# A change to a kernel

A Trainium2 kernel in Tile. Each change is traced through the code before it is run; then its result is given, and at the end why.

## The inputs

From the reference program:

~~~python
kernel_name = 'mk_xattn_seq_d2_seqx_r4_999e5a'
~~~

The reference program's inputs, by name, type and shape:

~~~text
x: float32 [1, 2048, 256]
ctx_768: float32 [1, 1601, 192]
L0_xattn_W_proj: float32 [192, 256]
L0_xattn_b_proj: float32 [256]
L0_xattn_g_state: float32 [256]
L0_xattn_beta_state: float32 [256]
L0_xattn_g_input: float32 [256]
L0_xattn_beta_input: float32 [256]
L0_xattn_g_out: float32 [256]
L0_xattn_beta_out: float32 [256]
L0_xattn_W_u: float32 [512, 256]
L0_xattn_b_u: float32 [256]
L0_xattn_W_r: float32 [512, 256]
L0_xattn_b_r: float32 [256]
L0_xattn_W_n: float32 [512, 256]
L0_xattn_b_n: float32 [256]
L1_xattn_ln1_g: float32 [256]
L1_xattn_ln1_b: float32 [256]
L1_xattn_ln2_g: float32 [256]
L1_xattn_ln2_b: float32 [256]
L1_xattn_ln3_g: float32 [256]
L1_xattn_ln3_b: float32 [256]
L1_xattn_sa_wq: float32 [256, 256]
L1_xattn_sa_bq: float32 [256]
L1_xattn_sa_wk: float32 [256, 256]
L1_xattn_sa_bk: float32 [256]
L1_xattn_sa_wv: float32 [256, 256]
L1_xattn_sa_bv: float32 [256]
L1_xattn_sa_wo: float32 [256, 256]
L1_xattn_sa_bo: float32 [256]
L1_xattn_ca_wq: float32 [256, 256]
L1_xattn_ca_bq: float32 [256]
L1_xattn_ca_wk: float32 [256, 192]
L1_xattn_ca_bk: float32 [256]
L1_xattn_ca_wv: float32 [256, 192]
L1_xattn_ca_bv: float32 [256]
L1_xattn_ca_wo: float32 [256, 256]
L1_xattn_ca_bo: float32 [256]
L1_xattn_mlp_w1: float32 [1024, 256]
L1_xattn_mlp_b1: float32 [1024]
L1_xattn_mlp_w2: float32 [256, 1024]
L1_xattn_mlp_b2: float32 [256]
~~~

## The kernel

This version passes the check below.

~~~python
import itertools
from collections import deque
from contextlib import ExitStack
import concourse.bass as bass
import concourse.tile as tile
from concourse import mybir
from concourse._compat import with_exitstack
from concourse.masks import make_identity
F32 = mybir.dt.float32
AF = mybir.ActivationFunctionType
ALU = mybir.AluOpType
AX = mybir.AxisListType
PSUM = bass.MemoryType.PSUM
P = 128
S = 2048
D = 256
L = 1601
C = 192
CK = 96
HEADS = 16
HD = 16
HP = 32
G = 4
DP = HEADS * HP
FF = 1024
NT = S // P
QB = 512
NQB = S // QB
EPS = 1e-5
_COLS = {}
_n = 0
for _name, _w in (
    ("b_proj", 2), ("g_state", 2), ("beta_state", 2), ("g_input", 2), ("beta_input", 2), ("b_r", 2),
    ("ln1_g", 2), ("ln1_b", 2), ("ln2_g", 2), ("ln2_b", 2), ("ln3_g", 2), ("ln3_b", 2),
    ("sa_bq", 4), ("sa_bk", 4), ("ca_bq", 4), ("ca_bk", 4), ("mlp_b1", 8),
):
    _COLS[_name] = (_n, _w)
    _n += _w
NCOLS = _n
_ROWS = {}
_n = 0
for _name, _w in (
    ("b_proj", D), ("b_u", D), ("b_n", D), ("g_out", D), ("beta_out", D),
    ("sa_bv", DP), ("sa_bo", D), ("ca_bv", DP), ("ca_bo", D), ("mlp_b2", D),
):
    _ROWS[_name] = (_n, _w)
    _n += _w
NROWS = _n
def chunks(n, step):
    return [(i, min(step, n - i)) for i in range(0, n, step)]
def even_blocks(n, parts):
    out, at = [], 0
    for i in range(parts):
        w = n // parts + (i < n % parts)
        out.append((at, w))
        at += w
    return out
@with_exitstack
def xattn_kernel(
    ctx: ExitStack,
    tc: tile.TileContext,
    x, xT, ctxT, cols, rows,
    w_proj, w_u, w_r, w_n,
    sa_wq, sa_wk, sa_wv, sa_wo,
    ca_wq, ca_wk, ca_wv, ca_wo,
    mlp_w1, mlp_w2,
    out,
):
    nc = tc.nc
    const = ctx.enter_context(tc.tile_pool(name="const", bufs=1))
    small = ctx.enter_context(tc.tile_pool(name="small", bufs=2))
    w_prep = tc.alloc_tile_pool(name="w_prep", bufs=1, side="right")
    ctx_sb = w_prep.tile([CK, 2, L], F32, name="ctx_sb")
    w_proj_sb = w_prep.tile([CK, 2, D], F32, name="w_proj_sb")
    nc.sync.dma_start(w_proj_sb, w_proj.rearrange("(c p) n -> p c n", p=CK))
    for c in range(2):
        nc.sync.dma_start(ctx_sb[:, c, :], ctxT[c * CK : (c + 1) * CK, :])
    cols_sb = const.tile([P, NCOLS], F32, name="cols_sb")
    nc.scalar.dma_start(cols_sb, cols)
    first_rows = _ROWS["sa_bv"][0]
    rows_sb = const.tile([P, NROWS - first_rows], F32, name="rows_sb")
    rows_of = {False: (rows_sb, first_rows)}
    ident = const.tile([P, P], F32, name="ident")
    make_identity(nc, ident)
    res = const.tile([P, NT, D], F32, name="res")
    def col(name, i):
        at, _ = _COLS[name]
        return cols_sb[:, at + i : at + i + 1]
    def row(name, p=P):
        at, w = _ROWS[name]
        t, base = rows_of[at < first_rows]
        return t[:p, at - base : at - base + w]
    def load_weights(pool, w, p, name):
        k, n = w.shape
        t = pool.tile([p, k // p, n], F32, name=name)
        nc.gpsimd.dma_start(t, w.rearrange("(c p) n -> p c n", p=p))
        return t
    def norm_stats(mv, src, t):
        st = small.tile([P, 6], F32, name="bn_st", bufs=4)
        nc.vector.bn_stats(st, src)
        nc.vector.bn_aggr(mv[:, t, :], st)
    def norm_rstd(mv):
        rstd = small.tile([P, NT], F32, name="rstd")
        nc.vector.tensor_scalar_add(rstd, mv[:, :, 1], EPS)
        nc.scalar.activation(rstd, rstd, AF.Sqrt)
        nc.vector.reciprocal(rstd, rstd)
        return rstd
    def normed(pool, src, mv, rstd, t):
        xn = pool.tile([P, D], F32, name="xn", bufs=3)
        nc.vector.tensor_scalar(
            xn, src, mv[:, t, 0:1], rstd[:, t : t + 1], ALU.subtract, ALU.mult
        )
        return xn
    def norm_transposed(pool, psum, src, mv, g, b, dst):
        rstd = norm_rstd(mv)
        for tb in range(NQB):
            pts = [psum.tile([P, QB], F32, name=f"ntr{c}") for c in range(2)]
            for i in range(4):
                t = tb * 4 + i
                xn = normed(pool, src[:, t, :], mv, rstd, t)
                for c in range(2):
                    nc.tensor.transpose(
                        pts[c][:, i * P : (i + 1) * P], xn[:, c * P : (c + 1) * P], ident
                    )
            for c in range(2):
                o = dst[:, c, tb * QB : (tb + 1) * QB]
                if c == 0:
                    nc.scalar.activation(o, pts[c], AF.Identity, bias=col(b, c), scale=col(g, c))
                else:
                    nc.vector.tensor_scalar(o, pts[c], col(g, c), col(b, c), ALU.mult, ALU.add)
    LC = chunks(L, P)
    with ExitStack() as l0:
        p0 = l0.enter_context(tc.tile_pool(name="p0", bufs=1))
        l0_rows = p0.tile([P, first_rows], F32, name="l0_rows")
        rows_of[True] = (l0_rows, 0)
        nc.scalar.dma_start(l0_rows, rows[:first_rows].partition_broadcast(P))
        nc.scalar.dma_start(rows_sb, rows[first_rows:].partition_broadcast(P))
        x_sb = p0.tile([P, NT, D], F32, name="x_sb")
        routed = p0.tile([P, NT, D], F32, name="routed")
        mv_r = p0.tile([P, NT, 2], F32, name="mv_r")
        mv_x = p0.tile([P, NT, 2], F32, name="mv_x")
        with ExitStack() as a:
            pa = a.enter_context(tc.tile_pool(name="pa", bufs=1))
            pw = a.enter_context(tc.tile_pool(name="pw", bufs=2))
            xT_sb = pa.tile([P, 2, S], F32, name="xT_sb")
            tokT = pa.tile([P, 2, L], F32, name="tokT")
            tok = pa.tile([P, len(LC), D], F32, name="tok")
            for c in range(2):
                nc.scalar.dma_start(xT_sb[:, c, :], xT[c * P : (c + 1) * P, :])
            for t4 in range(4):
                nc.sync.dma_start(
                    x_sb[:, t4 * 4 : (t4 + 1) * 4, :],
                    x[t4 * QB : (t4 + 1) * QB, :].rearrange("(t p) d -> p t d", p=P),
                )
            w_u_sb = load_weights(p0, w_u, P, "w_u_sb")
            w_r_sb = load_weights(p0, w_r, P, "w_r_sb")
            w_n_sb = load_weights(p0, w_n, P, "w_n_sb")
            sa_wk_sb = load_weights(w_prep, sa_wk, P, "sa_wk_sb")
            sa_wv_sb = load_weights(w_prep, sa_wv, P, "sa_wv_sb")
            ca_wk_sb = load_weights(w_prep, ca_wk, CK, "ca_wk_sb")
            ca_wv_sb = load_weights(w_prep, ca_wv, CK, "ca_wv_sb")
            with tc.tile_pool(name="ps_tok", bufs=4, space=PSUM) as ps:
                for n0, nw in even_blocks(L, 4):
                    for m in range(2):
                        pt = ps.tile([P, QB], F32, name="tok_ps")
                        for c in range(2):
                            nc.tensor.matmul(
                                pt[:, :nw],
                                w_proj_sb[:, c, m * P : (m + 1) * P],
                                ctx_sb[:, c, n0 : n0 + nw],
                                start=(c == 0),
                                stop=(c == 1),
                            )
                        nc.scalar.activation(
                            tokT[:, m, n0 : n0 + nw], pt[:, :nw], AF.Identity, bias=col("b_proj", m)
                        )
                for i, (k0, kw) in enumerate(LC):
                    pt = ps.tile([P, QB], F32, name="tok_ps")
                    for c in range(2):
                        nc.tensor.matmul(
                            pt[:kw, :D],
                            ctx_sb[:, c, k0 : k0 + kw],
                            w_proj_sb[:, c, :],
                            start=(c == 0),
                            stop=(c == 1),
                        )
                    nc.vector.tensor_add(tok[:kw, i, :], pt[:kw, :D], row("b_proj", kw))
            ps_s = a.enter_context(tc.tile_pool(name="ps_s", bufs=1, space=PSUM))
            ps_t = a.enter_context(tc.tile_pool(name="ps_t", bufs=2, space=PSUM))
            ps_r = a.enter_context(tc.tile_pool(name="ps_r", bufs=2, space=PSUM))
            def l0_scores(t):
                sc = ps_s.tile([P, 4 * QB], F32, name="l0_sc")
                for n0, nw in chunks(L, QB):
                    for c in range(2):
                        nc.tensor.matmul(
                            sc[:, n0 : n0 + nw],
                            xT_sb[:, c, t * P : (t + 1) * P],
                            tokT[:, c, n0 : n0 + nw],
                            start=(c == 0),
                            stop=(c == 1),
                        )
                nmx = small.tile([P, 1], F32, name="l0_nmx")
                nc.vector.tensor_reduce(nmx, sc[:, :L], AX.X, ALU.max, negate=True)
                nc.vector.tensor_scalar_mul(nmx, nmx, 1.0 / 16.0)
                pr = pw.tile([P, L], F32, name="l0_p")
                den = small.tile([P, 1], F32, name="l0_den")
                nc.scalar.activation(
                    pr, sc[:, :L], AF.Exp, bias=nmx, scale=1.0 / 16.0, accum_out=den
                )
                rden = small.tile([P, 1], F32, name="l0_rden")
                nc.vector.reciprocal(rden, den)
                return pr, rden
            def l0_values(t, pr, rden):
                pT = pw.tile([P, len(LC), P], F32, name="l0_pT")
                for c0, cw in chunks(len(LC), 4):
                    tp = ps_t.tile([P, 4, P], F32, name="l0_tp")
                    for i in range(cw):
                        k0, kw = LC[c0 + i]
                        nc.tensor.transpose(tp[:kw, i, :], pr[:, k0 : k0 + kw], ident)
                    full = [i for i in range(cw) if LC[c0 + i][1] == P]
                    if full:
                        if c0 % 8 == 0:
                            nc.vector.tensor_copy(pT[:, c0 : c0 + len(full), :], tp[:, : len(full), :])
                        else:
                            nc.scalar.copy(pT[:, c0 : c0 + len(full), :], tp[:, : len(full), :])
                    for i in range(len(full), cw):
                        kw = LC[c0 + i][1]
                        nc.vector.tensor_copy(pT[:kw, c0 + i, :], tp[:kw, i, :])
                rp = ps_r.tile([P, D], F32, name="l0_rp")
                for i, (k0, kw) in enumerate(LC):
                    nc.tensor.matmul(
                        rp,
                        pT[:kw, i, :],
                        tok[:kw, i, :],
                        start=(i == 0),
                        stop=(i == len(LC) - 1),
                    )
                nc.vector.tensor_scalar_mul(routed[:, t, :], rp, rden)
                norm_stats(mv_r, routed[:, t, :], t)
                norm_stats(mv_x, x_sb[:, t, :], t)
            pend = None
            for t in range(NT):
                got = l0_scores(t)
                if pend is not None:
                    l0_values(*pend)
                pend = (t, *got)
            l0_values(*pend)
        with ExitStack() as b:
            pb = b.enter_context(tc.tile_pool(name="pb", bufs=1))
            pw = b.enter_context(tc.tile_pool(name="pw2", bufs=2))
            ps_n = b.enter_context(tc.tile_pool(name="ps_n", bufs=2, space=PSUM))
            ps_g = b.enter_context(tc.tile_pool(name="ps_g", bufs=4, space=PSUM))
            ps_nT = pb.tile([P, 2, S], F32, name="ps_nT")
            in_nT = pb.tile([P, 2, S], F32, name="in_nT")
            rp_T = pb.tile([P, 2, S], F32, name="rp_T")
            mv_o = pb.tile([P, NT, 2], F32, name="mv_o")
            norm_transposed(pw, ps_n, x_sb, mv_x, "g_state", "beta_state", ps_nT)
            norm_transposed(pw, ps_n, routed, mv_r, "g_input", "beta_input", in_nT)
            def cat(first, c):
                return (first if c < 2 else in_nT)[:, c % 2, :]
            for qb in range(NQB):
                q = slice(qb * QB, (qb + 1) * QB)
                for m in range(2):
                    pr = ps_g.tile([P, QB], F32, name="gate_ps")
                    for c in range(4):
                        nc.tensor.matmul(
                            pr,
                            w_r_sb[:, c, m * P : (m + 1) * P],
                            cat(ps_nT, c)[:, q],
                            start=(c == 0),
                            stop=(c == 3),
                        )
                    r = pw.tile([P, QB], F32, name="r_sb")
                    nc.scalar.activation(r, pr, AF.Sigmoid, bias=col("b_r", m))
                    nc.vector.tensor_mul(rp_T[:, m, q], r, ps_nT[:, m, q])
            def token_gate(src, w, bias, t2, func, name):
                pg = ps_g.tile([P, 2, D], F32, name="gate_ps")
                for i in range(2):
                    t = 2 * t2 + i
                    for c in range(4):
                        nc.tensor.matmul(
                            pg[:, i, :],
                            cat(src, c)[:, t * P : (t + 1) * P],
                            w[:, c, :],
                            start=(c == 0),
                            stop=(c == 3),
                        )
                o = pw.tile([P, 2, D], F32, name=name)
                for i in range(2):
                    nc.vector.tensor_add(o[:, i, :], pg[:, i, :], row(bias))
                nc.scalar.activation(o, o, func)
                return o
            for t2 in range(NT // 2):
                xs = x_sb[:, 2 * t2 : 2 * t2 + 2, :]
                u = token_gate(ps_nT, w_u_sb, "b_u", t2, AF.Sigmoid, "u_sb")
                cand = token_gate(rp_T, w_n_sb, "b_n", t2, AF.Tanh, "cand_sb")
                nc.vector.tensor_sub(cand, cand, xs)
                nc.vector.tensor_mul(cand, cand, u)
                nc.vector.tensor_add(xs, xs, cand)
                for i in range(2):
                    norm_stats(mv_o, x_sb[:, 2 * t2 + i, :], 2 * t2 + i)
            rstd = norm_rstd(mv_o)
            for t in range(NT):
                xn = normed(pw, x_sb[:, t, :], mv_o, rstd, t)
                nc.vector.tensor_mul(xn, xn, row("g_out"))
                nc.vector.tensor_add(res[:, t, :], xn, row("beta_out"))
    def kept(ins):
        tc.keep_in_program_order(ins)
        return ins
    def mm(out_, lhsT, rhs, **kw):
        kept(nc.tensor.matmul(out_, lhsT, rhs, **kw))
    def transpose(out_, in_):
        kept(nc.tensor.transpose(out_, in_, ident))
    KCS = {"sa": chunks(S, P), "ca": chunks(L, P)}
    KBS = {"sa": even_blocks(S, 4), "ca": even_blocks(L, 4)}
    WV = HD + 1
    VW = HEADS * WV + HP - WV
    def heads(ap, w):
        return ap.rearrange("p (h w) -> p h w", w=w)
    kv_ca = ctx.enter_context(tc.tile_pool(name="kv_ca", bufs=1))
    k_ca = kv_ca.tile([P, G, L], F32, name="k_ca")
    v_ca = kv_ca.tile([P, len(KCS["ca"]), VW], F32, name="v_ca")
    ca_wq_sb = load_weights(kv_ca, ca_wq, P, "ca_wq_sb")
    ca_wo_sb = load_weights(kv_ca, ca_wo, P, "ca_wo_sb")
    sa_pool = tc.alloc_tile_pool(name="sa_pool", bufs=1)
    hT_sa = sa_pool.tile([P, 2, S], F32, name="hT_sa")
    k_sa = sa_pool.tile([P, G, S], F32, name="k_sa")
    v_sa = sa_pool.tile([P, len(KCS["sa"]), VW], F32, name="v_sa")
    sa_wq_sb = load_weights(sa_pool, sa_wq, P, "sa_wq_sb")
    sa_wo_sb = load_weights(sa_pool, sa_wo, P, "sa_wo_sb")
    nc.gpsimd.memset(v_ca, 1.0)
    nc.gpsimd.memset(v_sa, 1.0)
    kt = {"sa": k_sa, "ca": k_ca}
    vt = {"sa": v_sa, "ca": v_ca}
    wqs = {"sa": sa_wq_sb, "ca": ca_wq_sb}
    wos = {"sa": sa_wo_sb, "ca": ca_wo_sb}
    with ExitStack() as b:
        pb = b.enter_context(tc.tile_pool(name="prep", bufs=2, side="right"))
        ps = b.enter_context(tc.tile_pool(name="ps_prep", bufs=8, space=PSUM))
        mv = pb.tile([P, NT, 2], F32, name="mv_sa", bufs=1)
        for t in range(NT):
            norm_stats(mv, res[:, t, :], t)
        rstd = norm_rstd(mv)
        def bank():
            return ps.tile([P, QB], F32, name="prep_ps")
        def k_block(pre, w, src, g, n0, nw):
            pk = bank()
            for c in range(2):
                nc.tensor.matmul(
                    pk[:, :nw],
                    w[:, c, g * P : (g + 1) * P],
                    src[:, c, n0 : n0 + nw],
                    start=(c == 0),
                    stop=(c == 1),
                )
            nc.scalar.activation(
                kt[pre][:, g, n0 : n0 + nw], pk[:, :nw], AF.Identity, bias=col(f"{pre}_bk", g)
            )
        def v_block(pre, w, src, ci):
            k0, kw = KCS[pre][ci]
            pv = bank()
            for c in range(2):
                nc.tensor.matmul(
                    pv[:kw, :D],
                    src[:, c, k0 : k0 + kw],
                    heads(w[:, c, :], HP)[:, :, :HD],
                    start=(c == 0),
                    stop=(c == 1),
                )
            nc.vector.tensor_add(
                heads(vt[pre][:kw, ci, : HEADS * WV], WV)[:, :, :HD],
                heads(pv[:kw, :D], HD),
                heads(row(f"{pre}_bv", kw), HP)[:, :, :HD],
            )
        for tb in range(NQB):
            pts = [bank() for _ in range(2)]
            for i in range(4):
                t = tb * 4 + i
                xn = normed(pb, res[:, t, :], mv, rstd, t)
                for c in range(2):
                    nc.tensor.transpose(
                        pts[c][:, i * P : (i + 1) * P], xn[:, c * P : (c + 1) * P], ident
                    )
                nc.gpsimd.tensor_add(res[:, t, :], res[:, t, :], row("sa_bo"))
            o = hT_sa[:, :, tb * QB : (tb + 1) * QB]
            nc.scalar.activation(
                o[:, 0, :], pts[0], AF.Identity, bias=col("ln1_b", 0), scale=col("ln1_g", 0)
            )
            nc.vector.tensor_scalar(
                o[:, 1, :], pts[1], col("ln1_g", 1), col("ln1_b", 1), ALU.mult, ALU.add
            )
            for g in range(G):
                k_block("sa", sa_wk_sb, hT_sa, g, tb * QB, QB)
            for ci in range(4 * tb, 4 * tb + 4):
                v_block("sa", sa_wv_sb, hT_sa, ci)
        for n0, nw in KBS["ca"]:
            for g in range(G):
                k_block("ca", ca_wk_sb, ctx_sb, g, n0, nw)
        for ci in range(len(KCS["ca"])):
            v_block("ca", ca_wv_sb, ctx_sb, ci)
    w_prep.release()
    work = ctx.enter_context(tc.tile_pool(name="work", bufs=2, side="right"))
    ps_sc = ctx.enter_context(tc.tile_pool(name="ps_sc", bufs=2, space=PSUM))
    ps_mx = ctx.enter_context(tc.tile_pool(name="ps_mx", bufs=3, space=PSUM))
    ps_av = ctx.enter_context(tc.tile_pool(name="ps_av", bufs=1, space=PSUM))
    ons, shs = [], []
    for i in range(2):
        on = work.tile([P, QB // HP, HP], F32, name=f"on{i}", bufs=1)
        nc.gpsimd.memset(on, 0.0)
        ons.append(on)
        sh = work.tile([P, HP], F32, name=f"sh{i}", bufs=1)
        nc.gpsimd.memset(sh, 0.0)
        shs.append(sh)
    def bank():
        return ps_mx.tile([P, QB], F32, name="mx")
    ITEMS = [
        (pre, qb, g)
        for pre, qb in (
            ("sa", 0), ("sa", 1), ("ca", 0), ("sa", 2), ("ca", 1), ("sa", 3), ("ca", 2), ("ca", 3),
        )
        for g in range(G)
    ]
    START = []
    for pre, _, _ in ITEMS:
        START.append(START[-1][0] + START[-1][1] if START else 0)
        START[-1] = (START[-1], len(KCS[pre]))
    NU = START[-1][0] + START[-1][1]
    LEAD = 3
    qas, mxps, oTs, hTs = {}, {}, {}, {"sa": {}, "ca": {}}
    at = {}
    def later(u, step):
        at.setdefault(min(u, NU), []).append(step)
    def q_project(n):
        pre, qb, g = ITEMS[n]
        src = hT_sa[:, :, qb * QB : (qb + 1) * QB] if pre == "sa" else hTs["ca"][qb]
        pq = bank()
        for c in range(2):
            mm(pq, wqs[pre][:, c, g * P : (g + 1) * P], src[:, c, :], start=(c == 0), stop=(c == 1))
        qas[n] = work.tile([P, QB], F32, name="qa", bufs=3)
        mxps[n] = work.tile([P, 4, 4, 4], F32, name="mxp", bufs=3)
        kept(nc.scalar.activation(qas[n], pq, AF.Identity, bias=col(f"{pre}_bq", g)))
    def mx_pair(n, qt, kb, pr):
        pre, qb, g = ITEMS[n]
        k0, kw = KBS[pre][kb]
        for j in (2 * pr, 2 * pr + 1):
            r = slice(j * HP, (j + 1) * HP)
            mx = bank()
            mm(
                mx[:, :kw],
                qas[n][r, qt * P : (qt + 1) * P],
                kt[pre][r, g, k0 : k0 + kw],
                start=True,
                stop=True,
            )
            kept(nc.vector.tensor_reduce(mxps[n][:, j, qt, kb : kb + 1], mx[:, :kw], AX.X, ALU.max))
    def mx_finish(n):
        sh = shs[n % 2]
        kept(
            nc.vector.tensor_reduce(
                sh[:, :16].rearrange("p (j t) -> p j t", j=4), mxps[n], AX.X, ALU.max, negate=True
            )
        )
        shT = work.tile([P, HP], F32, name="shT")
        kept(nc.vector.transpose(shT, sh))
        d = tc.dram_tile([P, HP], F32, name=f"sh_dram{n}")
        nc.sync.dma_start(d, shT)
        nc.sync.dma_start(
            qas[n].rearrange("(j w) (t a x) -> w j t a x", w=HP, t=4, x=HP)[HD],
            d.rearrange("(a i j t) x -> i j t a x", a=4, i=2, j=4)[0],
        )
    PAIRS = [(qt, kb, pr) for qt in range(4) for kb in range(4) for pr in (1, 0)]
    def scores(n, ci, pr):
        pre, qb, g = ITEMS[n]
        k0, kw = KCS[pre][ci]
        sc = ps_sc.tile([P, 2, QB], F32, name="sc")
        for jj in range(2):
            j = 2 * pr + jj
            r = slice(j * HP, (j + 1) * HP)
            mm(sc[:kw, jj, :], kt[pre][r, g, k0 : k0 + kw], qas[n][r, :], start=True, stop=True)
        pt = work.tile([P, 2, QB], F32, name="pt", bufs=5)
        kept(nc.scalar.activation(pt[:kw], sc[:kw], AF.Exp, scale=HD**-0.5))
        return pt
    avs = {}
    def values(n, ci, pts, half):
        pre, qb, g = ITEMS[n]
        kw = KCS[pre][ci][1]
        if ci == 0 and half == 0:
            avs[n] = ps_av.tile([P, QB], F32, name="av")
        q = slice(half * QB // 2, (half + 1) * QB // 2)
        for j in range(4):
            h = g * 4 + j
            mm(
                avs[n][j * HP : (j + 1) * HP, q],
                vt[pre][:kw, ci, h * WV : h * WV + HP],
                pts[j // 2][:kw, j % 2, q],
                start=(ci == 0 and half == 0),
                stop=(ci == len(KCS[pre]) - 1),
                skip_group_check=True,
            )
    def item_end(n):
        pre, qb, g = ITEMS[n]
        if g == 0:
            oTs[pre, qb] = work.tile([P, G, QB], F32, name="oT", bufs=1)
        avT = work.tile([P, QB // HP, HP], F32, name="avT")
        kept(nc.vector.transpose(avT.rearrange("p b w -> p (b w)"), avs[n]))
        rs = work.tile([P, QB // HP], F32, name="rs16")
        kept(nc.vector.reciprocal(rs, avT[:, :, HD]))
        on = ons[n % 2]
        kept(
            nc.gpsimd.tensor_mul(
                on[:, :, :HD], avT[:, :, :HD], rs.unsqueeze(2).to_broadcast([P, QB // HP, HD])
            )
        )
        def back():
            kept(nc.vector.transpose(oTs[pre, qb][:, g, :], on.rearrange("p b w -> p (b w)")))
        u = START[n][0] + START[n][1]
        later(u + 2, back)
        if g == G - 1:
            for i, step in enumerate(o_project_steps(pre, qb)):
                later(u + 4 + i, step)
            if pre == "sa":
                for i, step in enumerate(norm_steps("ca", qb, "ln2", "ca_bo")):
                    later(u + 7 + i, step)
    def o_project_steps(pre, qb):
        oT = oTs[pre, qb]
        def step(t2):
            po = bank().rearrange("p (i d) -> p i d", i=2)
            for i in range(2):
                t = 2 * t2 + i
                for c in range(G):
                    mm(
                        po[:, i, :],
                        oT[:, c, t * P : (t + 1) * P],
                        wos[pre][:, c, :],
                        start=(c == 0),
                        stop=(c == G - 1),
                    )
            r = res[:, qb * 4 + 2 * t2 : qb * 4 + 2 * t2 + 2, :]
            kept(nc.vector.tensor_add(r, po, r))
        return [lambda t2=t2: step(t2) for t2 in range(2)]
    def norm_steps(kind, qb, ln, bias):
        t0 = qb * 4
        xns = []
        def stats():
            mvb = work.tile([P, 4, 2], F32, name="mvb")
            for i in range(4):
                st = small.tile([P, 6], F32, name="bn_st", bufs=4)
                kept(nc.vector.bn_stats(st, res[:, t0 + i, :]))
                kept(nc.vector.bn_aggr(mvb[:, i, :], st))
            rs = work.tile([P, 4], F32, name="rs")
            kept(nc.vector.tensor_scalar_add(rs, mvb[:, :, 1], EPS))
            kept(nc.scalar.activation(rs, rs, AF.Sqrt))
            kept(nc.vector.reciprocal(rs, rs))
            for i in range(4):
                xn = work.tile([P, D], F32, name="xn", bufs=4)
                kept(
                    nc.vector.tensor_scalar(
                        xn, res[:, t0 + i, :], mvb[:, i, 0:1], rs[:, i : i + 1],
                        ALU.subtract, ALU.mult,
                    )
                )
                xns.append(xn)
                kept(nc.gpsimd.tensor_add(res[:, t0 + i, :], res[:, t0 + i, :], row(bias)))
        def turn():
            hT = work.tile([P, 2, QB], F32, name="hT", bufs=2)
            for c in range(2):
                pt = bank()
                for i in range(4):
                    transpose(pt[:, i * P : (i + 1) * P], xns[i][:, c * P : (c + 1) * P])
                kept(
                    nc.scalar.activation(
                        hT[:, c, :], pt, AF.Identity, bias=col(f"{ln}_b", c), scale=col(f"{ln}_g", c)
                    )
                )
            hTs.setdefault(kind, {})[qb] = hT
        return [stats, turn]
    q_project(0)
    for b in PAIRS:
        mx_pair(0, *b)
    mx_finish(0)
    q_project(1)
    queue = deque()
    for n in range(1, len(ITEMS)):
        s, w = START[n - 1]
        for k, b in enumerate(PAIRS):
            queue.append((s - LEAD + k * w / len(PAIRS), True, lambda n=n, b=b: mx_pair(n, *b)))
        queue.append((s - LEAD + w - 0.5, False, lambda n=n: mx_finish(n)))
        if n + 1 < len(ITEMS):
            later(s - LEAD + w - 2, lambda n=n: q_project(n + 1))
    def ahead(until):
        want = 1
        while queue and want:
            due, pair, step = queue[0]
            if pair and want == 1 and sum(d < until for d, p, _ in itertools.islice(queue, 8) if p) >= 3:
                want = 3
            queue.popleft()
            step()
            want -= pair
        while queue and not queue[0][1]:
            queue.popleft()[2]()
    prev = None
    for n in range(len(ITEMS)):
        for ci in range(START[n][1]):
            u = START[n][0] + ci
            pts = []
            for half in range(2):
                pts.append(scores(n, ci, half))
                ahead(u + half * 0.5 + 0.5)
                if prev is not None:
                    values(*prev, half)
            if prev is not None and prev[0] != n:
                item_end(prev[0])
            for step in at.pop(u, []):
                step()
            prev = (n, ci, pts)
    for half in range(2):
        values(*prev, half)
    item_end(prev[0])
    ends = at.pop(NU)
    assert not at and not queue
    sa_pool.release()
    w_mlp = ctx.enter_context(tc.tile_pool(name="w_mlp", bufs=1))
    w1_sb = load_weights(w_mlp, mlp_w1, P, "w1_sb")
    w2_sb = load_weights(w_mlp, mlp_w2, P, "w2_sb")
    def mlp(qb):
        hT = hTs["mlp"][qb]
        hid = w_mlp.tile([P, FF // P, QB], F32, name="hid", bufs=2)
        for f2 in range(FF // P // 2):
            ph = ps_sc.tile([P, 2, QB], F32, name="sc")
            for i in range(2):
                f = 2 * f2 + i
                for c in range(2):
                    mm(
                        ph[:, i, :],
                        w1_sb[:, c, f * P : (f + 1) * P],
                        hT[:, c, :],
                        start=(c == 0),
                        stop=(c == 1),
                    )
                kept(
                    nc.scalar.activation(hid[:, f, :], ph[:, i, :], AF.Gelu, bias=col("mlp_b1", f))
                )
        o = w_mlp.tile([P, 4, D], F32, name="o", bufs=2)
        for i2 in range(2):
            po = bank().rearrange("p (i d) -> p i d", i=2)
            for i in range(2):
                t = 2 * i2 + i
                for f in range(FF // P):
                    mm(
                        po[:, i, :],
                        hid[:, f, t * P : (t + 1) * P],
                        w2_sb[:, f, :],
                        start=(f == 0),
                        stop=(f == FF // P - 1),
                    )
            t0 = qb * 4 + 2 * i2
            kept(nc.vector.tensor_add(o[:, 2 * i2 : 2 * i2 + 2, :], po, res[:, t0 : t0 + 2, :]))
        nc.sync.dma_start(
            out[qb * QB : (qb + 1) * QB, :].rearrange("(t p) d -> p t d", p=P), o
        )
    def norm(qb):
        for step in norm_steps("mlp", qb, "ln3", "mlp_b2"):
            step()
    norm(0)
    norm(1)
    mlp(0)
    ends[0]()
    norm(2)
    mlp(1)
    for step in ends[1:]:
        step()
    norm(3)
    mlp(2)
    mlp(3)
def kernel(**inputs):
    import numpy as np
    import concourse.bacc as bacc
    from concourse.bass_utils import run_bass_kernel_spmd
    a = {k: np.asarray(v) for k, v in inputs.items()}
    l0 = {k[len("L0_xattn_"):]: v for k, v in a.items() if k.startswith("L0_xattn_")}
    l1 = {k[len("L1_xattn_"):]: v for k, v in a.items() if k.startswith("L1_xattn_")}
    def padded(w, one=None):
        o = np.zeros((*w.shape[:-1], HEADS, HP), w.dtype)
        o[..., :HD] = w.reshape(*w.shape[:-1], HEADS, HD)
        if one is not None:
            o[..., HD] = one
        return o.reshape(*w.shape[:-1], DP)
    vec = {
        "b_proj": l0["b_proj"], "g_state": l0["g_state"], "beta_state": l0["beta_state"],
        "g_input": l0["g_input"], "beta_input": l0["beta_input"], "b_r": l0["b_r"],
        "b_u": l0["b_u"], "b_n": l0["b_n"], "g_out": l0["g_out"], "beta_out": l0["beta_out"],
        "mlp_b1": l1["mlp_b1"], "mlp_b2": l1["mlp_b2"],
    }
    for k in ("ln1_g", "ln1_b", "ln2_g", "ln2_b", "ln3_g", "ln3_b"):
        vec[k] = l1[k]
    for pre in ("sa", "ca"):
        vec[f"{pre}_bq"] = padded(l1[f"{pre}_bq"])
        vec[f"{pre}_bk"] = padded(l1[f"{pre}_bk"], 1.0)
        vec[f"{pre}_bv"] = padded(l1[f"{pre}_bv"], 1.0)
        vec[f"{pre}_bo"] = l1[f"{pre}_bo"]
    arrays = {
        "x": a["x"][0],
        "xT": a["x"][0].T,
        "ctxT": a["ctx_768"][0].T,
        "cols": np.concatenate([vec[k].reshape(w, P) for k, (_, w) in _COLS.items()], 0).T,
        "rows": np.concatenate([vec[k] for k in _ROWS], 0),
        "w_proj": l0["W_proj"], "w_u": l0["W_u"], "w_r": l0["W_r"], "w_n": l0["W_n"],
    }
    for pre in ("sa", "ca"):
        for k in ("wq", "wk", "wv"):
            arrays[f"{pre}_{k}"] = padded(l1[f"{pre}_{k}"].T)
        arrays[f"{pre}_wo"] = padded(l1[f"{pre}_wo"]).T
    arrays["mlp_w1"] = l1["mlp_w1"].T
    arrays["mlp_w2"] = l1["mlp_w2"].T
    nc = bacc.Bacc("TRN2", target_bir_lowering=False, num_devices=1)
    arrays = {f"in_{k}_dram": np.ascontiguousarray(v) for k, v in arrays.items()}
    args = [
        nc.dram_tensor(k, v.shape, mybir.dt.from_np(v.dtype), kind="ExternalInput").ap()
        for k, v in arrays.items()
    ]
    args.append(nc.dram_tensor("out_0_dram", (S, D), F32, kind="ExternalOutput").ap())
    with tile.TileContext(nc) as tc:
        xattn_kernel(tc, *args)
    r = run_bass_kernel_spmd(nc, [arrays], core_ids=[0])
    return r.results[0]["out_0_dram"].reshape(1, S, D)
~~~

## The check

Each version is built for the chip and then run in the instruction-level simulator with its race detector on. The run must end, and the outputs must be finite and agree with the reference within bounds. A version can fail by a data race, a semaphore race, a deadlock, NaN or inf, wrong values, a read of memory that it has not written, or a refusal by the build. The simulator fills memory that was never written with NaN and refuses most reads of bytes that still belong to an earlier tile. Tile gives a tile its slot at its first write; tiles of one tag take their slots in the order in which the code first writes them, while other ready work may be reordered; a deadlock over slots is found when the kernel is built. The race detector takes semaphore waits and drains, with what follows from them, as order. Queue order serves between TensorE's matmuls and transposes, except in the row-tile case below; on another engine it does not order a compute instruction's write after an earlier compute instruction's read, whatever the distance. It also counts as data races, when nothing orders them, two engines on one PSUM bank and 32-partition quadrant, reads included; two matmuls from different row tiles of one tiling mode into one bank and quadrant; and two Pool instructions in which different Q7 cores both read or both write the same 16 partitions, the cores being counted from each operand's start partition. A wait on an engine's compute instruction covers its earlier compute instructions. Most reads of SBUF or PSUM bytes last written under another tensor's name are refused, padding included.

## Change 1, to the kernel above

~~~diff
--- before.py
+++ after.py
@@ -426,6 +426,7 @@
         START[-1] = (START[-1], len(KCS[pre]))
     NU = START[-1][0] + START[-1][1]
     LEAD = 3
+    LAG = 2
     qas, mxps, oTs, hTs = {}, {}, {}, {"sa": {}, "ca": {}}
     at = {}
     def later(u, step):
@@ -477,7 +478,7 @@
             j = 2 * pr + jj
             r = slice(j * HP, (j + 1) * HP)
             mm(sc[:kw, jj, :], kt[pre][r, g, k0 : k0 + kw], qas[n][r, :], start=True, stop=True)
-        pt = work.tile([P, 2, QB], F32, name="pt", bufs=5)
+        pt = work.tile([P, 2, QB], F32, name="pt", bufs=6)
         kept(nc.scalar.activation(pt[:kw], sc[:kw], AF.Exp, scale=HD**-0.5))
         return pt
     avs = {}
@@ -486,16 +487,15 @@
         kw = KCS[pre][ci][1]
         if ci == 0 and half == 0:
             avs[n] = ps_av.tile([P, QB], F32, name="av")
-        q = slice(half * QB // 2, (half + 1) * QB // 2)
+        r = slice(half * P // 2, min((half + 1) * P // 2, kw))
         for j in range(4):
             h = g * 4 + j
             mm(
-                avs[n][j * HP : (j + 1) * HP, q],
-                vt[pre][:kw, ci, h * WV : h * WV + HP],
-                pts[j // 2][:kw, j % 2, q],
+                avs[n][j * HP : (j + 1) * HP, :],
+                vt[pre][r, ci, h * WV : h * WV + HP],
+                pts[j // 2][r, j % 2, :],
                 start=(ci == 0 and half == 0),
-                stop=(ci == len(KCS[pre]) - 1),
-                skip_group_check=True,
+                stop=(ci == len(KCS[pre]) - 1 and half == 1),
             )
     def item_end(n):
         pre, qb, g = ITEMS[n]
@@ -598,24 +598,29 @@
             want -= pair
         while queue and not queue[0][1]:
             queue.popleft()[2]()
-    prev = None
+    pend = deque()
     for n in range(len(ITEMS)):
         for ci in range(START[n][1]):
             u = START[n][0] + ci
-            pts = []
-            for half in range(2):
-                pts.append(scores(n, ci, half))
-                ahead(u + half * 0.5 + 0.5)
-                if prev is not None:
-                    values(*prev, half)
-            if prev is not None and prev[0] != n:
-                item_end(prev[0])
+            old = pend.popleft() if len(pend) == LAG else None
+            hi = scores(n, ci, 1)
+            if old:
+                values(*old, 0)
+            lo = scores(n, ci, 0)
+            ahead(u + 0.5)
+            ahead(u + 1)
+            if old:
+                values(*old, 1)
+                if old[0] != (pend[0][0] if pend else n):
+                    item_end(old[0])
             for step in at.pop(u, []):
                 step()
-            prev = (n, ci, pts)
-    for half in range(2):
-        values(*prev, half)
-    item_end(prev[0])
+            pend.append((n, ci, (lo, hi)))
+    while pend:
+        old = pend.popleft()
+        for half in range(2):
+            values(*old, half)
+    item_end(old[0])
     ends = at.pop(NU)
     assert not at and not queue
     sa_pool.release()
~~~

### Trace

1. Hunks in order.
 - `LAG = 2` is added as a Python constant.
 - Tag `pt` in pool `work` goes from 5 to 6 slots of [128, 2, 512] fp32.
 - `values` now splits the contraction rows (0–63 and 64–kw) instead of the output columns. Each matmul writes all 512 columns of the single `av` bank, `stop` moves to half 1, and `skip_group_check` goes.
 - The main loop defers values by two units through `pend`, in the order hi scores, values half 0, lo scores, two `ahead` calls, values half 1.
 - A new tail loop drains `pend`.

2. Space. `pt` grows by 4096 B per partition, so the attention phase is added up.
 - const: 192 + 7168 + 512 + 16384 = 24256.
 - small: 128 + 128 + 192 = 448.
 - `kv_ca`: 25632 + 14944 + 4096 + 4096 = 48768.
 - `sa_pool`: 16384 + 32768 + 18368 + 4096 + 4096 = 75712.
 - `work`: on 4096, sh 256, qa 6144, mxp 768, shT 256, pt 24576, oT 8192, avT 4096, rs16 128, mvb 64, rs 64, xn 4096, hT 8192 = 60928.
 - The sum is 210112 B against about 208 KiB. It fits by about 2,700 B. After `sa_pool.release()`, the 57344 B of `w_mlp` sit in the freed 75712 B.

3. Slots of `pt`. At unit u the live pairs are u-2 (`old`), u-1 and u, six tiles. `hi` of unit u takes a slot of unit u-3's pair, whose last reader, `values(*old, 1)`, was issued in unit u-1. That is before the new write in code order, so no slot cycle forms. In the first two units `old` is None and no values run; the third unit starts them.

4. Rows. For kw = 128 the halves are 0:64 and 64:128. The last "ca" chunk is 1601 - 12·128 = 65 rows, giving 0:64 and 64:65. `pt[:kw]` is written for all 65 rows, and `v_ca` is memset whole. No unwritten row is read and no slice is empty. `(lo, hi)` gives `pts[0]` heads 0 and 1 (`pr` = 0) and `pts[1]` heads 2 and 3, matching `j // 2`. Both operands start at partition 0 or 64, which are legal row positions.

5. Accumulation flags. `start` is true only for ci 0, half 0. Each j writes quadrant j, and the Trainium skill's PSUM page says that a first matmul clears bits per bank and quadrant written, so the four groups do not clear one another. Half 1 adds onto set bits, and the sum over all rows is the same product as before. Each group now has one start and one stop, so no printed line shows a need for the dropped flag.

6. Bookkeeping. The last chunk of item n is consumed at unit end+1, where `old[0] != pend[0][0]` holds and `item_end` runs. Its earliest step goes to `later(u + 2, ...)`, that is end+2, which lies ahead. For the final item every step clamps to `NU`, and `at.pop(NU)` finds them. The next `av` is first written at unit end+2, after the transpose that reads the previous one was emitted, so the one-slot tag `av` turns over.

7. Does anything order half 0 against half 1? Half 0 contracts on partitions 0–63 and half 1 on 64–127: two row tiles, each 64 rows by 32 columns. Both write `avs[n][j * HP : (j + 1) * HP, :]`, the same bank and quadrant. The old code used all kw rows in both halves, so only column tiles differed and the question could not arise. The PSUM page of the Trainium skill says that different row tiles may not access one bank at the same time and that software must synchronize them. Tile gives two TensorE instructions queue order only.

8. Middle trip, with mx work queued. Between half 0 and half 1 come the lo scores and at least two pairs, four `mx` matmuls on 3 slots. The fourth waits for the reduce of the first, and that reduce waited for a matmul issued after half 0. That wait covers half 0, so this pair is ordered by semaphore.

9. Between half 1 of one unit and half 0 of the next there are only due steps and `hi`, whose `sc` slot waits for the Exp of the previous `hi`. That Exp followed a matmul issued before half 1, so its wait does not cover half 1. The scores between are 32-row tiles, another tiling mode, and may carry the order through. This place is doubtful but is not needed for the verdict.

10. The tail: `for half in range(2): values(*old, half)` with nothing between. `pend` holds (31, 11) and (31, 12). For (31, 11), kw = 128: four matmuls from rows 0–63, then at once four from rows 64–127, of the same 64×32 mode, into the same `av` bank, quadrant by quadrant. Half 1 of quadrant 0 is four instructions after half 0 of quadrant 0.

11. Could a wait hide there? The tail matmuls read `lo` and `hi` of unit (31, 11) and `v_ca`. Any wait on those Exps precedes or accompanies half 0, and the Exps depend on scores matmuls issued earlier still, so no such wait can cover half 0. `av` is already held, so there is no slot wait. `kept` calls `tc.keep_in_program_order`, whose body is not printed; by its name it fixes program order, which is queue order and not a completion wait. No score, mx matmul or DVE read stands between. Half 0 of (31, 12) then follows half 1 of (31, 11) just as bare. The suspicion stands.

12. Ranking. The unordered pair in the tail exists on every schedule, because the matmuls are kept in program order and carry no wait. Space, slots, rows, flags and step scheduling give no earlier refusal, hang or unwritten read. The numbers themselves would be right if the writes landed in order. The forecast is a data race on the `av` PSUM bank between the two row tiles, certain in the tail loop and possible between units of the main loop.

Verdict before the run: it fails with a data race (chance of passing: 6 in 100).

### Result

The version failed with a data race.

~~~text
PsumBankConflict: PSUM bank conflict (core 0): PE WRITE(av_2520) and the earlier PE WRITE(av_2520) both use PSUM bank 7, partitions 0-31, and nothing orders them: the earlier instruction is PE instruction #1073 and engine PE is only synchronized with PE instructions through #1069. PSUM collision: two Tensor Engine matmuls from different row tiles (stationary operands at SBUF partitions 64 and 0, tiling mode 64x32) write the same PSUM bank quadrant (partitions 0-31 and 0-31) without ordering. The PE array runs different row tiles of one tiling mode concurrently; on trn2 this is NRT error 1004 (PSUM_COLLISION) at 4 or more fp32 columns per matmul and silently wrong sums at 1-2 columns.
Prior Instruction I-2542 :  PE Matmult out=[dt.float32@av_2520_set:[[512, 32], [1, 512]]] in=[dt.float32@pt_2443_set+65536:[[1024, 64], [1, 512]], dt.float32@v_sa_1794_set+293888:[[4592, 64], [1, 32]]] start_tensor_calc=False stop_tensor_calc=False tile_size=(64, 32) tile_position=(64, 0) 
Current Instruction I-2551 :  PE Matmult out=[dt.float32@av_2520_set:[[512, 32], [1, 512]]] in=[dt.float32@pt_2501_set:[[1024, 64], [1, 512]], dt.float32@v_sa_1794_set+287:[[4592, 64], [1, 32]]] start_tensor_calc=False stop_tensor_calc=False tile_size=(64, 32) tile_position=(0, 0) 
~~~

## Trying a fix

Steps 7 and 9 found this: I-2542 is `v_sa` chunk 0 from partition 64 (offset 64·4592), I-2551 chunk 1 from partition 0 (offset 287), both in bank 7, with PE instruction #1073 unordered past #1069. Each row half needs its own bank, which also mends step 10's tail.

~~~diff
--- before.py
+++ after.py
@@ -402,5 +402,5 @@
     work = ctx.enter_context(tc.tile_pool(name="work", bufs=2, side="right"))
     ps_sc = ctx.enter_context(tc.tile_pool(name="ps_sc", bufs=2, space=PSUM))
-    ps_mx = ctx.enter_context(tc.tile_pool(name="ps_mx", bufs=3, space=PSUM))
+    ps_mx = ctx.enter_context(tc.tile_pool(name="ps_mx", bufs=2, space=PSUM))
     ps_av = ctx.enter_context(tc.tile_pool(name="ps_av", bufs=1, space=PSUM))
     ons, shs = [], []
@@ -486,15 +486,15 @@
         pre, qb, g = ITEMS[n]
         kw = KCS[pre][ci][1]
-        if ci == 0 and half == 0:
-            avs[n] = ps_av.tile([P, QB], F32, name="av")
+        if ci == 0:
+            avs[n, half] = ps_av.tile([P, QB], F32, name=f"av{half}")
         r = slice(half * P // 2, min((half + 1) * P // 2, kw))
         for j in range(4):
             h = g * 4 + j
             mm(
-                avs[n][j * HP : (j + 1) * HP, :],
+                avs[n, half][j * HP : (j + 1) * HP, :],
                 vt[pre][r, ci, h * WV : h * WV + HP],
                 pts[j // 2][r, j % 2, :],
-                start=(ci == 0 and half == 0),
-                stop=(ci == len(KCS[pre]) - 1 and half == 1),
+                start=(ci == 0),
+                stop=(ci == len(KCS[pre]) - 1),
             )
     def item_end(n):
@@ -502,6 +502,9 @@
         if g == 0:
             oTs[pre, qb] = work.tile([P, G, QB], F32, name="oT", bufs=1)
-        avT = work.tile([P, QB // HP, HP], F32, name="avT")
-        kept(nc.vector.transpose(avT.rearrange("p b w -> p (b w)"), avs[n]))
+        parts = [work.tile([P, QB // HP, HP], F32, name="avT") for _ in range(2)]
+        for half in range(2):
+            kept(nc.vector.transpose(parts[half].rearrange("p b w -> p (b w)"), avs[n, half]))
+        avT = parts[0]
+        kept(nc.vector.tensor_add(avT, avT, parts[1]))
         rs = work.tile([P, QB // HP], F32, name="rs16")
         kept(nc.vector.reciprocal(rs, avT[:, :, HD]))
~~~

Each `av` bank now sees matmuls starting at one partition only, and the halves are summed before the reciprocal. PSUM stays at 4 + 2 + 2 = 8 banks. Both parts use the two `avT` slots, so SBUF does not grow. Two `mx` slots suffice, since every `bank()` tile is read before the next is needed. The main risk is the last "ca" chunk, whose upper half is one row in a smaller tile at partition 64. Chance of passing: 86 in 100.

The patched version passed the check.

The passing run bears out separate banks for the two row halves, though the patched version was not run on a chip. This cures the fault and keeps the lag and the row split. It gives up one `mx` slot and spends both `avT` slots on one item, with a further transpose and an add. "Each row half needs its own bank" is too strong: a completion wait between the halves would also order them.

## Why change 1 failed

Different row tiles of one tiling mode must not write one PSUM bank and quadrant unordered, as the message and the Trainium skill's PSUM page state; queue order does not serve. Before the change both halves contracted `:kw` from partition 0 and differed only in columns. A chip would be harmed: that page measures error 1004 at 4 or more fp32 columns, and these matmuls write 512.

The trace in hindsight. The forecast was right. Step 7 decided it.

Step 12 calls the race "certain in the tail loop and possible between units". The reported pair lies between the values of chunk 0 and those of chunk 1, which the main loop issues in units 2 and 3, so it is met long before the tail.

Step 9's "there are only due steps and `hi`" leaves out `item_end(old[0])`, which also stands there at item boundaries. It adds no matmul, but its transpose reads `av` after half 1, and the next item's first write to the one `av` slot waits for that transpose, so the pair at an item boundary is ordered.

The result settles step 9's doubt as far as the race detector goes: it did not take the scores between as carrying the order. The synchronization that the message reports agrees with step 8, likely through the reduce of the first `mx` matmul. The failing run stopped before the tail. The patched version runs the tail with the halves in separate banks, so no run tested step 10's pair as the change had it. Step 11 took `kept` as queue order only, from a body not printed.

To carry over. When a change splits a matmul's contraction rows so that successive accumulating matmuls sit in different row tiles of one mode, check that each pair writing the same PSUM bank and quadrant has between them a wait that covers the earlier matmul, both within a unit and from one unit to the next, or give the row tiles separate banks.
